# A change to a kernel

A Trainium2 kernel in raw Bass. Each change is traced through the code before it is run; then its result is given, and at the end why.

## The inputs

From the reference program:

~~~python
kernel_name = 'mk_seq_preln_d1_jaxref_r4_0ed402'
~~~

The reference program's inputs, by name, type and shape:

~~~text
L0_attn_x: float32 [4, 1024, 256]
L0_attn_Wq: float32 [256, 256]
L0_attn_bq: float32 [256]
L0_attn_Wk: float32 [256, 256]
L0_attn_bk: float32 [256]
L0_attn_Wv: float32 [256, 256]
L0_attn_bv: float32 [256]
L0_attn_Wo: float32 [256, 256]
L0_attn_bo: float32 [256]
L0_ffn_norm_weight: float32 [256]
L0_ffn_gate_weight: bfloat16 [8, 256]
L0_ffn_gate_bias: bfloat16 [8]
L0_ffn_mlp1_weight: bfloat16 [8, 512, 256]
L0_ffn_mlp1_bias: bfloat16 [8, 512]
L0_ffn_mlp2_weight: bfloat16 [8, 256, 256]
L0_ffn_mlp2_bias: bfloat16 [8, 256]
~~~

## The kernel

This version passes the check below. Parts that the changes do not touch are left out, as marked.

~~~python
from contextlib import ExitStack
import concourse.bass as bass
from concourse import mybir
FP32 = mybir.dt.float32
FP32R = mybir.dt.float32r
BF16 = mybir.dt.bfloat16
INT32 = mybir.dt.int32
ALU = mybir.AluOpType
ACT = mybir.ActivationFunctionType
AX_X = mybir.AxisListType.X
P = 128
B, L, E = 4, 1024, 256
H, HD = 16, 16
NE, TOPK, FI = 8, 2, 256
LIMIT, ALPHA, EPS = 7.0, 1.702, 1e-5
CT = E // P
TT = L // P
HG = 4
NG = H // HG
KT = L // P
STEPS = NG * KT
C = 512
NCH = L // C
TC = C // P
NF = 2 * NE
SROWS = 6 * HD
MROWS = 2
VW = HD + 1
SCALE = HD ** -0.5
SAFE_SCORE = 60.0
PRODUCTS = ((0, 3), (1, 2), (2, 1))
def looped(value):
    return not isinstance(value, int)
def block_kernel(nc, x, wqk, bqk, wv, bv, wo, bo, nw, gate, gate_b, w1, b1, w2, b2, rope, ident_in, heads_in, rank_in, ones_in,
                 out, safe_score=SAFE_SCORE):
    AT = {"x_next": 8, "stats1": 1, "rstd1": 1, "xn": 4, "xT0": 7, "xT1": 8, "qk0": 10, "qk1": 12, "qk2": 22,
          "qk3": 30, "rope": 2, "part1": 3, "length": 5, "part2": 7, "part3": 10, "v0": 37, "v1": 42, "gmax": 1,
          "guard": 4, "flag": 6, "x1_in": 0, "x1_b": 11, "wo0": 13, "wo1": 14, "stats2": 15, "rstd2": 16, "xc": 17, "ss":
          18, "ms": 18, "rrms": 20, "nf": 22, "nfT": 24, "logits": 26, "gates1": 26, "etop": 27, "gates2": 28,
# ... lines 40 to 42 left out
    PREP = {}
    POST = {}
    EXPERTS = {}
    def place(table, half, *stages):
        table.setdefault(divmod(half, 2), []).extend(stages)
    for st in ("x_next", "stats1", "rstd1", "xn"):
# ... lines 49 to 55 left out
        for st in ("rope", "part1", "length", "part2", "part3"):
            place(PREP, h + AT[st], (st, a))
    for st in ("gmax", "guard", "flag"):
        place(PREP, h + AT["length"] + AT[st], (st, 0))
    for st in ("x1_in", "x1_b", "stats2", "rstd2", "xc", "ss", "ms", "rrms", "nf", "nfT", "logits", "gates1", "etop",
               "gates2", "combT"):
# ... lines 62 to 72 left out
        h, after = (FFN0 + (i * 3 // 2 * 2 if PAIRED else 3 * i) for i in (f, f + 1))
        for st, off in (("tanh", TANH), ("hidden", HIDDEN), ("w2", W2AT), ("lo", LO)):
            place(EXPERTS, (after + off - 2) if off >= 2 else h + off, (st, f))
    h = FFN0 + ((NF + LAG - 1) * 3 // 2 * 2 if PAIRED else 3 * (NF + LAG - 1)) + 1
    FINAL = h // 2
    place(EXPERTS, h, ("final", 0))
    ORDER = ("down", "tanh", "hidden", "w2", "lo", "up", "final")
    for l in EXPERTS.values():
        l.sort(key=lambda e: (ORDER.index(e[0]), e[1]))
    HEAD = [("stats1", 0, 0), ("rstd1", 0, 0), ("xn", 0, 0), ("x_in", 0, 1), ("early", 0, 0), ("xT", 0, 0), ("xT", 1, 0)]
    for i in range(4 * NCH + 2):
        tile = [(j % 4, j // 4) for j in (i, i - 1, i - 2)]
        if i < 4 * NCH:
# ... lines 86 to 90 left out
        if i == 0:
            HEAD += [("stats1", 0, 1), ("rstd1", 0, 1)]
        if i == 1:
            HEAD += [("xn", 0, 1), ("x_next", 0, 1)]
        if i == 2:
            HEAD += [("weights", 0, 0)]
        if i % 4 == 3:
            HEAD += [("v", 0, i // 4), ("v", 1, i // 4)]
        if i == 3:
            HEAD += [("xT", 0, 1), ("xT", 1, 1)]
        if 1 <= i <= 4 * NCH:
            HEAD += [("part1", *tile[1])]
        if i < 4 * NCH:
            HEAD += [("sum", *tile[0])]
    HEAD += [("gmax", 0, 1), ("guard", 0, 1), ("flag", 0, 1)]
    HEAD_BANKS = 4
    FILLS = ("xT", "qk", "v", "length", "guard", "wo", "nfT", "logits", "combT", "b2")
    PREP_FILLS = sum(st in FILLS and st != "guard" for l in PREP.values() for st, _ in l)
    POST_FILLS = sum(st in FILLS for l in POST.values() for st, _ in l)
    class Beside:
        def at(self, base, b, n, prep, post):
            self.n, self.last = base, None
            if looped(base) or base:
                for step in range(STEPS):
                    for half in range(2):
                        for _ in self.stages(b, n, step, half, prep, post, False):
                            pass
                self.n = base
# ... lines 119 to 135 left out
        def head(self):
            made = []
            for st, a, n in HEAD:
                k = (self.n, made[-HEAD_BANKS] if len(made) >= HEAD_BANKS else None, True)
                if st in FILLS:
                    made.append((st, a, n))
                    self.n, self.last = self.n + 1, made[-1]
                yield st, a, 0, n, k
    ctx = ExitStack()
    with ctx:
        def sb(name, shape, dt):
            return ctx.enter_context(nc.sbuf_tensor(name, shape, dt))
        def ps(name, shape, dt):
            return ctx.enter_context(nc.psum_tensor(name, shape, dt))
        def sem(name):
            return ctx.enter_context(nc.semaphore(name))
        def scratch(name, shape, dt):
            return nc.dram_tensor(name, shape, dt, kind="Internal").ap()
        q_scr = scratch("q_scr", (B, NCH, 3, E, C), BF16)
        k_scr = scratch("k_scr", (B, 3, E, L), BF16)
        m_scr = scratch("m_scr", (B, MROWS, H, L), BF16)
        o_scr = scratch("o_scr", (B * NCH, NG, P, C), FP32)
        rec_scr = scratch("rec_scr", (B * NCH, NG, HG, C), FP32)
        wqk_sb = sb("wqk_sb", [P, CT, 2 * E], FP32)
        bqk_sb = sb("bqk_sb", [P, 4], FP32)
        wv_sb = sb("wv_sb", [P, CT, E], FP32)
        bv_sb = sb("bv_sb", [P, E], FP32)
        wo_sb = sb("wo_sb", [P, CT, E], FP32)
        bo_sb = sb("bo_sb", [P, E], FP32)
# ... lines 165 to 177 left out
        rank = sb("rank", [P, NE], FP32)
        half_pow = sb("half_pow", [P, TC], FP32)
        X = sb("X", [P, TC, E], FP32)
        xn = sb("xn", [P, TC, E], FP32)
        xnT = sb("xnT", [P, CT, C], FP32)
        qb = sb("qb", [P, 2, C], FP32)
        sw = sb("sw", [P, 2, C], FP32)
        rot = sb("rot", [P, 2, C], FP32)
# ... lines 186 to 188 left out
        V = sb("V", [P, KT, H, VW], FP32)
        Qs = sb("Qs", [P, 2, HG, C], BF16)
        Ks = sb("Ks", [P, 2, HG, L], BF16)
        probs = sb("probs", [P, 2, HG * C], FP32)
        O = sb("O", [P, 2, C], FP32)
        Op = sb("Op", [P, CT, C], FP32)
        rec_b = sb("rec_b", [P, C], FP32)
        sums_c = sb("sums_c", [P, 16], FP32)
        rec_c = sb("rec_c", [P, 16], FP32)
        Mt = sb("Mt", [H, MROWS, L], BF16)
        mx = sb("mx", [P, TT, H], FP32)
        X1s = sb("X1s", [P, 2, TC, E], FP32)
        xc = sb("xc", [P, 2, TC, E], BF16)
        nf = sb("nf", [P, TC, E], BF16)
        x2b = sb("x2b", [P, TC, E], BF16)
        nfT = sb("nfT", [P, CT, C], BF16)
        acc = sb("acc", [P, TC, E], FP32)
        combT = sb("combT", [2 * NE, C], FP32R)
# ... lines 207 to 214 left out
        act_sb = sb("act_sb", [P, 2, C], FP32)
        st1, st2 = sb("st1", [P, TC, 6], FP32), sb("st2", [P, TC, 6], FP32)
        mv1, mv2 = sb("mv1", [P, TC, 2], FP32), sb("mv2", [P, TC, 2], FP32)
        var1, rstd1, var2, rstd2, ss, ms, rrms, top1, top2, pickm, dtop, etop, w_1, w_2 = (
            sb(n, [P, TC], FP32) for n in ("var1", "rstd1", "var2", "rstd2", "ss", "ms", "rrms", "top1", "top2",
                                           "pickm", "dtop", "etop", "w_1", "w_2"))
# ... lines 221 to 230 left out
        S = ps("S", [P, 2, 2 * C], FP32)
        OP = ps("OP", [P, C], FP32)
        A = ps("A", [P, C], FP32)
        BB = ps("BB", [P, C], FP32)
        D = ps("D", [P, C], FP32)
        c_ld, c_late, c_set, c_set2, passed = (sem(n) for n in ("c_ld", "c_late", "c_set", "c_set2", "passed"))
        d_full = sem("d_full")
        x_ld, stat1, aggr1, var1_s, rstd1_s, xn_s, xnT_s = (
            sem(n) for n in ("x_ld", "stat1", "aggr1", "var1_s", "rstd1_s", "xn_s", "xnT_s"))
# ... lines 240 to 245 left out
        ex_mm, ex_red, ex_t, m_set, m_w, m_zero = (sem(n) for n in ("ex_mm", "ex_red", "ex_t", "m_set", "m_w", "m_zero"))
# ... lines 247 to 258 left out
        cb_s, fo_s, x2_s, out_w = sem("cb_s"), sem("fo_s"), sem("x2_s"), sem("out_w")
        N_LOADS, N_LATE = 6, 12
        N_CONST_SET2 = 5
        STACK = 16 * (2 * len(PRODUCTS) + 1)
        EX_STACK = 16 * 2 * len(PRODUCTS)
        GATES1, GATING = 13, 18
        PAIRS = 2 * STEPS
        x_v = x.rearrange("b (n t p) c -> (b n) p t c", p=P, t=TC)
        out_v = out.rearrange("b (n t p) c -> (b n) p t c", p=P, t=TC)
        def bank_of(filling):
            k, _, ahead = filling
            return (D, A, BB, OP)[k % HEAD_BANKS] if ahead else D
        def in_head(u):
            return not looped(u) and u < NCH
        def alone(u):
            return not looped(u) and u == B * NCH - 1
        def expert_banks(u, i):
            if alone(u):
                s_banks = [S[:, k // 2, C * (k % 2):C * (k % 2 + 1)] for k in range(4)]
                return (A[:, :], s_banks[0])[i % 2], (BB[:, :], s_banks[1])[i % 2], s_banks[2 + i % 2]
            return A[:, :], BB[:, :], D[:, :]
        def wait_apart(engine, *waits):
            for signal, value in waits:
                engine.wait_ge(signal, value)
                engine.sem_inc(passed, 1)
        FILLED0 = NCH * PREP_FILLS + 1
        FILLED1 = FILLED0 + NCH * PREP_FILLS + 1 + POST_FILLS
        LOOP_FILLS = NCH * (PREP_FILLS + POST_FILLS) + 1
# ... lines 287 to 294 left out
            def body(b, prep, base):
                beside.at(base, b - 1, NCH - 1, True, looped(b) or b >= 1)
                for n in range(NCH):
                    w = NCH * b + n
                    for s in range(STEPS):
                        def aside(place):
                            for now in beside.stages(b, n, s, place, prep, looped(b) or w >= 1, looped(b) or w >= 2):
                                stage(*now)
                        attend(b, n, s, prep, aside)
                if prep:
                    turn(b + 1)
# ... lines 306 to 318 left out
        def _(sp):
# ... lines 320 to 333 left out
            def stack(b, n, g, signal, shifts):
# ... lines 335 to 343 left out
                if shifts:
                    sp.dma_start(Qs[SROWS:SROWS + MROWS, g % 2, :, :],
                                 m_scr[b, :, HG * g:HG * (g + 1), C * n:C * (n + 1)]).then_inc(signal, 16)
            def flag_of(b):
                return sp.value_load(exact_flag[0:1, bass.ds(b, 1)], min_val=0, max_val=1)
            def stage(st, a, bb, n, filling):
                k, bank = filling[0], bank_of(filling)
                u = NCH * bb + n
                if st == "weights":
                    sp.wait_ge(c_set2, N_CONST_SET2)
                    for i in range(B):
                        sp.dma_start(m_scr[i].rearrange("r h t -> h r t"), Mt[:, :, :]).then_inc(m_zero, 16)
                elif st == "x_in" or st == "x_next" and u + 1 < B * NCH:
                    of = u if st == "x_in" else u + 1
                    if of:
                        sp.wait_ge(xn_s, TC * of)
                    sp.dma_start(X[:, :, :], x_v[bass.ds(of, 1)].rearrange("o p t c -> (o p) t c")).then_inc(x_ld, 16)
                elif st == "part3":
                    sp.wait_ge(qk_p3, 4 * u + a + 1)
                    ch = slice(P * (a % 2), P * (a % 2 + 1))
                    to = q_scr[bb, n, :, ch, :] if a < 2 else k_scr[bb, :, ch, C * n:C * (n + 1)]
                    sp.dma_start(to.rearrange("a p t -> p a t"), parts[:, a % 2, :, :]).then_inc(scr_w[a % 2], 16)
                elif st == "x1_in":
                    if looped(bb) or bb:
                        sp.wait_ge(acc_s, 2 * u)
                    sp.dma_start(X1s[:, n, :, :], x_v[bass.ds(u, 1)].rearrange("o p t c -> (o p) t c")).then_inc(x1_ld, 16)
                elif st == "final":
                    sp.wait_ge(x2_s, 2 * (u + 1))
                    sp.dma_start(out_v[bass.ds(u, 1)].rearrange("o p t c -> (o p) t c"), acc[:, :, :]).then_inc(out_w, 16)
            def output_way(b, n, g, kt, place):
                u = NCH * b + n
                G = NG * u + g
                if (kt, place) == (0, 1):
                    sp.wait_ge(o_ev, G + 1)
                    sp.dma_start(o_scr[bass.ds(u, 1), g].rearrange("o p t -> (o p) t"), O[:, g % 2, :]).then_inc(o_w, 16)
                if (kt, place) == (1, 1):
                    wait_apart(sp, (o_w, 16 * (G + 1)))
# ... lines 381 to 453 left out
        def _(pe):
            mm = nc.tensor.matmul
            def read_of(st, a, u):
                return {"xT": (xnT_s, 2 * u + a + 1), "qk": (qk_b, 4 * u + a + 1), "length": (nrm_red, 4 * u + a + 1),
                        "guard": (nsqa_s, u // NCH + 1), "v": (vn_s, 2 * u + a + 1), "wo": (x1_s, 2 * u + a + 1), "nfT": (nfT_s, u + 1),
                        "down": (m2_ev, 2 * (NF * u + a + 1)), "logits": (gating, GATING * u + 1), "combT": (combT_s, u + 1), "b2": (acc_s, 2 * u + a + 1)}[st]
            def stage(st, a, bb, n, filling):
# ... lines 461 to 464 left out
                if st == "weights":
                    pe.wait_ge(c_late, 16 * N_LATE)
                elif st == "early":
                    pe.wait_ge(c_set, 4)
                elif st == "xT":
                    pe.wait_ge(xn_s, TC * (u + 1))
                    for t in range(TC):
                        last = nc.tensor.transpose(bank[:, P * t:P * (t + 1)], xn[:, t, P * a:P * (a + 1)], ident[:, :])
                    last.then_inc(d_full, 1)
                elif st == "qk":
                    pe.wait_ge(xnT_s, 2 * (u + 1))
                    for c in range(CT):
                        last = mm(bank[:, :], wqk_sb[:, c, P * a:P * (a + 1)], xnT[:, c, :], start=c == 0, stop=c == CT - 1)
                    last.then_inc(d_full, 1)
                elif st == "length":
                    pe.wait_ge(qk_sq, 4 * u + a + 1)
                    mm(bank[:, :], same_head[:, :], sq[:, :], start=True, stop=True).then_inc(d_full, 1)
                elif st == "guard" and n == NCH - 1:
                    pe.wait_ge(nsq_s, bb + 1)
                    for t in range(2):
                        last = nc.tensor.transpose(bank[0:1, P * t:P * (t + 1)], nsq2[:, t:t + 1], ident[:, :])
                    last.then_inc(d_full, 1)
                elif st == "v":
                    for t in range(2):
                        for c in range(CT):
                            last = mm(bank[:, E * t:E * (t + 1)], xnT[:, c, P * (2 * a + t):P * (2 * a + t + 1)], wv_sb[:, c, :],
                                      start=c == 0, stop=c == CT - 1)
                    last.then_inc(d_full, 1)
                elif st == "wo":
                    pe.wait_ge(on_s, 2 * (u + 1))
                    for t in range(2):
                        tok = P * (2 * a + t)
                        for c in range(CT):
                            last = mm(bank[:, E * t:E * (t + 1)], Op[:, c, tok:tok + P], wo_sb[:, c, :],
                                      start=c == 0, stop=c == CT - 1)
                    last.then_inc(d_full, 1)
                elif st == "nfT":
                    pe.wait_ge(nf_s, TC * (u + 1))
                    for c in range(CT):
                        for t in range(TC):
                            last = nc.tensor.transpose(bank[:, :].bitcast(BF16)[:, C * c + P * t:C * c + P * (t + 1)],
                                                       nf[:, t, P * c:P * (c + 1)], identb[:, :])
                    last.then_inc(d_full, 1)
                elif st == "logits":
                    pe.wait_ge(nfT_s, u + 1)
# ... lines 510 to 570 left out
            def scores(b, n, s, j2):
                g, kt = divmod(s, KT)
                u = NCH * b + n
                if j2 == 0 and kt == 0:
                    pe.wait_ge(st_ld[g % 2], STACK * (2 * u + g // 2 + 1))
                if s or n or looped(b) or b:
                    pe.wait_ge(exp_done, PAIRS * u + 2 * s + j2 - 1)
                for i in range(2):
                    j = 2 * j2 + i
                    last = mm(S[:, j2, C * i:C * (i + 1)], Ks[0:SROWS + MROWS, g % 2, j, P * kt:P * (kt + 1)],
                              Qs[0:SROWS + MROWS, g % 2, j, :], start=True, stop=True)
                last.then_inc(s_done, 1)
            def values(b, n, s):
                g, kt = divmod(s, KT)
                u = NCH * b + n
                pe.wait_ge(exp_done, PAIRS * u + 2 * (s + 1))
                if n == 0 and g == 0:
                    pe.wait_ge(v_s, KT * b + kt + 1)
                if kt == 0 and (g or n or looped(b) or b):
                    pe.wait_ge(o_ev, NG * u + g)
                for j in range(HG):
                    last = mm(OP[32 * j:32 * j + VW, :], V[:, kt, HG * g + j, :], probs[:, s % 2, C * j:C * (j + 1)],
                              start=kt == 0, stop=kt == KT - 1)
                last.then_inc(av_done, 1)
            def attend(b, n, s, prep, aside, place=None):
                if aside is None:
                    return
                after = (b, n, s + 1) if s + 1 < STEPS else (b, n + 1, 0) if n + 1 < NCH else None
                if after:
                    scores(*after, 0)
                aside(0)
                if after:
                    scores(*after, 1)
                values(b, n, s)
                aside(1)
            def turn(b):
# ... lines 607 to 632 left out
                scores(b, 0, 0, 1)
            pe.wait_ge(c_ld, 16 * N_LOADS)
            run(pe, Beside(), stage, attend, lambda: pe.wait_ge(c_set2, N_CONST_SET2), turn)
        @block.scalar
        def _(act):
            def stage(st, a, bb, n, filling):
                k, bank = filling[0], bank_of(filling)
                u = NCH * bb + n
                if st == "xT" and a == 0:
                    act.wait_ge(d_full, k + 1)
                    nc.scalar.copy(xnT[:, 0, :], bank[:, :]).then_inc(xnT_s, 1)
                elif st == "qk":
                    act.wait_ge(d_full, k + 1)
                    if looped(u) or u or a >= 2:
                        act.wait_ge(qk_sw, 4 * u + a - 1)
                        act.wait_ge(qk_cos, 4 * u + a - 1)
                    nc.scalar.activation(qb[:, a % 2, :], bank[:, :], ACT.Identity, bias=bqk_sb[:, a:a + 1]).then_inc(qk_b, 1)
                elif st == "part1":
                    act.wait_ge(qk_rot, 4 * u + a + 1)
                    if looped(u) or u or a >= 2:
                        act.wait_ge(scr_w[a % 2], 32 * u + 16 * (a // 2))
                    nc.scalar.copy(parts[:, a % 2, 0, :], rot[:, a % 2, :]).then_inc(qk_p1, 1)
                    if looped(u) or u or a:
                        act.wait_ge(nrm_red, 4 * u + a)
                    nc.scalar.activation(sq[:, :], rot[:, a % 2, :], ACT.Square).then_inc(qk_sq, 1)
                elif st == "part2":
                    act.wait_ge(qk_r1, 4 * u + a + 1)
                    nc.scalar.copy(parts[:, a % 2, 1, :], sw[:, a % 2, :]).then_inc(qk_p2, 1)
                elif st == "ss":
                    for t in range(TC):
                        act.wait_ge(xc_s, TC * u + t + 1)
                        if t:
                            act.wait_ge(ss_s, TC * u + t)
                        nc.scalar.activation(sqs[:, :], xc[:, n, t, :], ACT.Square, accum_out=ss[:, t:t + 1]).then_inc(ss_s, 1)
                elif st == "nfT":
                    act.wait_ge(d_full, k + 1)
                    nc.scalar.copy(nfT[:, :, :].rearrange("p c t -> p (c t)"), bank[:, :].bitcast(BF16)).then_inc(nfT_s, 1)
                elif st == "etop":
                    act.wait_ge(dtop_s, u + 1)
                    nc.scalar.activation(etop[:, :], dtop[:, :], ACT.Exp).then_inc(etop_s, 1)
                elif st == "hidden" and alone(u):
                    upper_half(a, u)
                elif st == "tanh":
                    act.wait_ge(g_s, NF * u + a + 1)
                    if looped(u) or u or a >= 2:
                        act.wait_ge(act_s, NF * u + a - 1)
                    nc.scalar.activation(th_sb[:, a % 2, :], g_sb[:, a % 2, :], ACT.Tanh, scale=ALPHA / 2).then_inc(th_s, 1)
                    e, it = divmod(a, 2)
                    if it == 1 and (looped(u) or e + 2 < NE or u + 1 < B * NCH):
                        wait_apart(act, (m1_mm, 4 * NE * u + 4 * (e + 1)), (w2_s, NE * u + e + 1))
                        load_expert((e + 2) % NE)
            def upper_half(a, u):
                e, it = divmod(a, 2)
                act.wait_ge(act_s, NF * u + a + 1)
                if e >= 2:
                    act.wait_ge(m2_mm, NF * u + 2 * (e - 1))
                nc.scalar.copy(act_hi[:, e % 2, it, :], act_sb[:, a % 2, :]).then_inc(hi_s, 1)
            def load_expert(e):
                act.dma_start(W1[:, e % 2, :, :], w1[e]).then_inc(w1_ld[e % 2], 16)
                act.dma_start(W2b[:, e % 2, :], w2[e]).then_inc(w2_ld[e % 2], 16)
            def exps(b, n, s, j2):
                u = NCH * b + n
                act.wait_ge(s_done, PAIRS * u + 2 * s + j2 + 1)
                if j2 == 0 and (s >= 2 or n or looped(b) or b):
                    act.wait_ge(av_done, STEPS * u + s - 1)
                nc.scalar.activation(probs[:, s % 2, 2 * C * j2:2 * C * (j2 + 1)], S[:, j2, :], ACT.Exp,
                                     scale=SCALE).then_inc(exp_done, 1)
            def take_output(b, n, g):
                G = NG * (NCH * b + n) + g - 1
                act.wait_ge(av_done, KT * (G + 1))
                if looped(G) or G >= 2:
                    act.wait_ge(o_w, 16 * (G - 1))
                nc.scalar.copy(O[:, (g - 1) % 2, :], OP[:, :]).then_inc(o_ev, 1)
            def attend(b, n, s, prep, aside, place=None):
# ... lines 707 to 720 left out
                aside(1)
            act.wait_ge(c_ld, 16 * N_LOADS)
            for slot in range(2):
                load_expert(slot)
            run(act, Beside(), stage, attend, lambda: None, lambda b: None)
        @block.gpsimd
        def _(pool):
            tt = nc.gpsimd.tensor_tensor
            def stage(st, a, bb, n, filling):
                k, bank = filling[0], bank_of(filling)
                u = NCH * bb + n
                if st == "early":
                    pool.wait_ge(c_ld, 16 * N_LOADS)
                elif st == "rstd1":
                    pool.wait_ge(var1_s, u + 1)
                    tt(rstd1[:, :], var1[:, :], half_pow[:, :], ALU.pow).then_inc(rstd1_s, 1)
                elif st == "rope":
                    cols, q = slice(C * n, C * (n + 1)), a % 2
                    if not in_head(u):
                        pool.wait_ge(qk_b, 4 * u + a + 1)
                        pool.wait_ge(qk_r1, 4 * u + a - 1)
                        pool.wait_ge(qk_sq, 4 * u + a - 1)
                        tt(rot[:, q, :], qb[:, q, :], cos_sb[:, cols], ALU.mult).then_inc(qk_cos, 1)
                    pool.wait_ge(qk_sw, 4 * u + a + 1)
                    tt(sw[:, q, :], sw[:, q, :], sin_sb[:, cols], ALU.mult).then_inc(qk_sin, 1)
                    if not in_head(u):
                        pool.wait_ge(qk_cos, 4 * u + a + 1)
                        pool.wait_ge(qk_sin, 4 * u + a + 1)
                        tt(rot[:, q, :], rot[:, q, :], sw[:, q, :], ALU.add).then_inc(qk_rot, 1)
                elif st == "length":
                    pool.wait_ge(qk_p1, 4 * u + a + 1)
                    tt(sw[:, a % 2, :], rot[:, a % 2, :], parts[:, a % 2, 0, :], ALU.subtract).then_inc(qk_r1, 1)
                elif st == "x1_b":
                    wait_apart(pool, (x1_ld, 16 * (u + 1)))
                    tt(X1s[:, n, :, :], X1s[:, n, :, :], bo_sb[:, None, :].to_broadcast([P, TC, E]), ALU.add).then_inc(x1_b, 1)
                elif st == "rstd2":
                    pool.wait_ge(var2_s, u + 1)
                    tt(rstd2[:, :], var2[:, :], half_pow[:, :], ALU.pow).then_inc(rstd2_s, 1)
                elif st == "rrms":
                    pool.wait_ge(ms_s, u + 1)
                    tt(rrms[:, :], ms[:, :], half_pow[:, :], ALU.pow).then_inc(rrms_s, 1)
                elif st == "w2":
                    e, it = divmod(a, 2)
                    if it == 0:
                        wait_apart(pool, (w2_ld[e % 2], 16 * (4 * u + e // 2 + 1)))
                        if looped(u) or u or e >= 2:
                            wait_apart(pool, (m2_mm, NF * u + 2 * (e - 1)))
                        nc.gpsimd.tensor_scalar(W2[:, e % 2, :], W2b[:, e % 2, :], 1.0, 1.0, ALU.mult, ALU.mult).then_inc(w2_s, 1)
                elif st == "lo":
                    e, it = divmod(a, 2)
                    if looped(u) or u or e >= 2:
                        pool.wait_ge(m2_mm, NF * u + 2 * (e - 1))
                    pool.wait_ge(hi_s, NF * u + a + 1)
                    tt(act_lo[:, e % 2, it, :], act_sb[:, a % 2, :], act_hi[:, e % 2, it, :].bitcast(FP32),
                       ALU.subtract).then_inc(lo_s, 1)
            def attend(b, n, s, prep, aside, place=None):
                g, kt = divmod(s, KT)
                if kt == 5 and place in (None, 0) and g % 2 == 0 and s < STEPS \
                        and not (isinstance(b, int) and b == 0 and n == 0 and g == 0):
                    u, c = (NCH * b + n, 0) if g else (NCH * b + n - 1, 1)
                    if b is not B or g == 0:
                        pool.wait_ge(rec_r, 64 * (NG * u + 2 * (c + 1)))
                        pool.wait_ge(o_r, 64 * (NG * u + 2 * (c + 1)))
                        tt(Op[:, c, :], Op[:, c, :], rec_b[:, :], ALU.mult).then_inc(on_s, 1)
                if aside is not None:
                    aside(0)
                    aside(1)
            pool.wait_ge(c_set, 1)
            run(pool, Beside(), stage, attend, lambda: pool.wait_ge(c_late, 16 * N_LATE), lambda b: None)
        @block.vector
        def _(dve):
            v = nc.vector
            def norm_stats(src, st, mv, var, stat_s, aggr_s, var_s, u):
                for t in range(TC):
                    v.bn_stats(st[:, t, :], src[:, t, :]).then_inc(stat_s, 1)
                for t in range(TC):
                    wait_apart(dve, (stat_s, TC * u + t + 1))
                    v.bn_aggr(mv[:, t, :], st[:, t, :]).then_inc(aggr_s, 1)
                dve.wait_ge(aggr_s, TC * (u + 1))
                v.tensor_scalar(var[:, :], mv[:, :, 1], EPS, None, ALU.add).then_inc(var_s, 1)
            def stage(st, a, bb, n, filling):
                k, bank = filling[0], bank_of(filling)
                u = NCH * bb + n
                if st == "early":
                    v.memset(V[:, :, :, HD:VW], 1.0).then_inc(c_set, 1)
                    dve.wait_ge(c_ld, 16 * N_LOADS)
                    v.tensor_copy(same_head[:, :], same_head_f[:, :]).then_inc(c_set, 1)
                elif st == "weights":
                    dve.wait_ge(c_late, 16 * N_LATE)
                    v.memset(Mt[:, :, :], 0.0).then_inc(c_set2, 1)
                    v.tensor_copy(identb[:, :], ident[:, :]).then_inc(c_set2, 1)
                    v.tensor_copy(b1f[:, :, 0, :], b1_sb[:, :, 0, :]).then_inc(c_set2, 1)
                    v.tensor_scalar(b1f[:, :, 1, :], b1_sb[:, :, 1, :], 1.0, None, ALU.add).then_inc(c_set2, 1)
                    v.tensor_copy(b2f[:, :], b2_sb[:, :]).then_inc(c_set2, 1)
                    dve.wait_ge(c_set2, N_CONST_SET2)
                elif st == "stats1":
                    dve.wait_ge(x_ld, 16 * (u + 1))
                    norm_stats(X, st1, mv1, var1, stat1, aggr1, var1_s, u)
                elif st == "xn":
                    dve.wait_ge(rstd1_s, u + 1)
                    for t in range(TC):
                        v.tensor_scalar(xn[:, t, :], X[:, t, :], mv1[:, t, 0:1], rstd1[:, t:t + 1],
                                        ALU.subtract, ALU.mult).then_inc(xn_s, 1)
                elif st == "xT" and a == 1:
                    dve.wait_ge(d_full, k + 1)
                    v.tensor_copy(xnT[:, 1, :], bank[:, :]).then_inc(xnT_s, 1)
                elif st == "rope":
                    wait_apart(dve, (qk_b, 4 * u + a + 1), *([(qk_p3, 4 * u + a - 1)] if looped(u) or u or a >= 2 else []))
                    v.stream_shuffle(sw[:, a % 2, :], qb[:, a % 2, :], [r ^ HG for r in range(32)]).then_inc(qk_sw, 1)
                    if in_head(u):
                        dve.wait_ge(qk_b, 4 * u + a + 1)
# ... lines 832 to 835 left out
                elif st == "sum":
                    dve.wait_ge(qk_cos, 4 * u + a + 1)
                    dve.wait_ge(qk_sin, 4 * u + a + 1)
                    v.tensor_tensor(rot[:, a % 2, :], rot[:, a % 2, :], sw[:, a % 2, :], ALU.add).then_inc(qk_rot, 1)
                elif st == "part3":
                    dve.wait_ge(qk_p2, 4 * u + a + 1)
                    v.tensor_tensor(parts[:, a % 2, 2, :], sw[:, a % 2, :], parts[:, a % 2, 1, :], ALU.subtract).then_inc(qk_p3, 1)
                elif st == "length":
                    t, hf = divmod(a, 2)
                    dve.wait_ge(d_full, k + 1)
                    v.reduce_max(nsq[:, t, 2 * hf + n:2 * hf + n + 1], bank[:, :], AX_X).then_inc(nrm_red, 1)
                elif st == "gmax" and n == NCH - 1:
                    dve.wait_ge(nrm_red, 4 * (u + 1))
# ... lines 849 to 866 left out
                elif st == "wo":
                    dve.wait_ge(x1_b, u + 1)
                    dve.wait_ge(d_full, k + 1)
                    xh = X1s[:, n, 2 * a:2 * a + 2, :].rearrange("p t c -> p (t c)")
                    v.tensor_tensor(xh, bank[:, :], xh, ALU.add).then_inc(x1_s, 1)
                elif st == "stats2":
                    dve.wait_ge(x1_s, 2 * (u + 1))
                    norm_stats(X1s[:, n], st2, mv2, var2, stat2, aggr2, var2_s, u)
                elif st == "xc":
                    dve.wait_ge(rstd2_s, u + 1)
                    for t in range(TC):
                        v.tensor_scalar(xc[:, n, t, :], X1s[:, n, t, :], mv2[:, t, 0:1], rstd2[:, t:t + 1],
                                        ALU.subtract, ALU.mult).then_inc(xc_s, 1)
                elif st == "ms":
                    dve.wait_ge(ss_s, TC * (u + 1))
                    v.tensor_scalar(ms[:, :], ss[:, :], 1.0 / E, EPS, ALU.mult, ALU.add).then_inc(ms_s, 1)
                elif st == "nf":
                    dve.wait_ge(rrms_s, u + 1)
                    for t in range(TC):
                        v.scalar_tensor_tensor(nf[:, t, :], xc[:, n, t, :], rrms[:, t:t + 1], nw_sb[:, :],
                                               ALU.mult, ALU.mult).then_inc(nf_s, 1)
                elif st == "logits":
                    dve.wait_ge(d_full, k + 1)
                    v.tensor_tensor(lgb[:, :, :], bank[:, 0:TC * NE].rearrange("p (t e) -> p t e", e=NE),
                                    gate_b_sb[:, None, :].to_broadcast([P, TC, NE]), ALU.add).then_inc(gating, 1)
# ... lines 892 to 895 left out
                elif st == "combT":
                    dve.wait_ge(d_full, k + 1)
                    v.tensor_copy(combT[:, :], bank[0:2 * NE, :]).then_inc(combT_s, 1)
                elif st == "b2":
                    dve.wait_ge(d_full, k + 1)
                    if looped(u) or u:
                        dve.wait_ge(out_w, 16 * u)
                    v.tensor_copy(acc[:, 2 * a:2 * a + 2, :].rearrange("p t c -> p (t c)"), bank[:, :]).then_inc(acc_s, 1)
                elif st in ("up", "hidden", "down"):
                    expert(st, a, u)
                elif st == "final":
                    final(u, n)
            def chain(u, k):
                done = [k]
                def link(ins):
                    done[0] += 1
                    ins.then_inc(gating, 1)
                    dve.wait_ge(gating, GATING * u + done[0])
                    return done[0]
                return link
            def over_experts(x):
                return x[:, :, None].to_broadcast([P, TC, NE])
            def gates1(u):
                link = chain(u, 1)
                def first_of(onehot, logits, top):
                    link(v.reduce_max(top[:, :], logits, AX_X))
                    link(v.tensor_tensor(pick[:, :, :], logits, over_experts(top), ALU.is_equal))
                    link(v.tensor_tensor(pick[:, :, :], pick[:, :, :], rank[:, None, :].to_broadcast([P, TC, NE]), ALU.mult))
                    link(v.reduce_max(pickm[:, :], pick[:, :, :], AX_X))
                    return link(v.tensor_tensor(onehot[:, :, :], pick[:, :, :], over_experts(pickm), ALU.is_equal))
# ... lines 926 to 945 left out
            def expert(st, f, u):
# ... lines 947 to 966 left out
                if st == "hidden":
                    dve.wait_ge(th_s, n + 1)
                    v.scalar_tensor_tensor(th_sb[:, q, :], th_sb[:, q, :], 1.0, g_sb[:, q, :], ALU.add, ALU.mult).then_inc(t1_s, 1)
                    dve.wait_ge(t1_s, n + 1)
                    dve.wait_ge(l_s, n + 1)
                    if looped(u) or u or f >= 2:
                        dve.wait_ge(lo_s, n - 1)
                    v.scalar_tensor_tensor(act_sb[:, q, :], l_sb[:, q, :], 1.0 + LIMIT, th_sb[:, q, :],
                                           ALU.min, ALU.mult).then_inc(act_s, 1)
                    if not alone(u):
                        dve.wait_ge(act_s, n + 1)
                        if looped(u) or u or e >= 2:
                            dve.wait_ge(m2_mm, NF * u + 2 * (e - 1))
                        v.tensor_copy(act_hi[:, e % 2, it, :], act_sb[:, q, :]).then_inc(hi_s, 1)
            def final(u, n):
                accv, x1v = (t[:, :, :].rearrange("p t c -> p (t c)") for t in (acc, X1s[:, n]))
                cb, xcv = (t[:, :, :].rearrange("p t c -> p (t c)") for t in (x2b, xc[:, n]))
                dve.wait_ge(m2_ev, 2 * NF * (u + 1))
                v.tensor_copy(cb, accv).then_inc(cb_s, 1)
                dve.wait_ge(cb_s, u + 1)
                v.tensor_tensor(cb, cb, xcv, ALU.add).then_inc(fo_s, 1)
                dve.wait_ge(fo_s, u + 1)
                for hf in range(2):
                    r = slice(C * hf, C * (hf + 1))
                    v.tensor_tensor(accv[:, r], x1v[:, r], cb[:, r], ALU.add).then_inc(x2_s, 1)
            def move_v(b, kt):
                if looped(b) or b >= 0:
                    dve.wait_ge(av_done, NCH * STEPS * b + NCH * STEPS - KT + kt + 1)
                dve.wait_ge(vn_s, 4 * (b + 2))
                v.tensor_copy(V[:, kt, :, 0:HD], Vn[:, kt, :, :]).then_inc(v_s, 1)
            def attend(b, n, s, prep, aside, place=None):
                g, kt = divmod(s, KT)
                first = isinstance(b, int) and b == 0 and n == 0 and g == 0
                if b is not B or g == 0:
                    G = NG * (NCH * b + n) + g - 1
# ... lines 1002 to 1070 left out
def kernel(**inputs):
# ... lines 1072 to 1076 left out
    for name, a in {**layouts(_np, inputs), **constants(_np)}.items():
        a = _np.ascontiguousarray(a)
        arrays[f"in_{name}"] = a
        args[name] = nc.dram_tensor(f"in_{name}", a.shape, mybir.dt.from_np(a.dtype), kind="ExternalInput").ap()
    args["out"] = nc.dram_tensor("out_0", (B, L, E), FP32, kind="ExternalOutput").ap()
# ... lines 1082 to 1085 left out
~~~

## The check

Each version is built for the chip and then run in the instruction-level simulator with its race detector on. The run must end, and the outputs must be finite and agree with the reference within bounds. A version can fail by a data race, a semaphore race, a deadlock, NaN or inf, wrong values, a read of memory that it has not written, or a refusal by the build. The simulator fills memory that was never written with NaN and refuses most reads of bytes that still belong to an earlier tile. The race detector takes semaphore waits and drains, with what follows from them, as order. Queue order serves between TensorE's matmuls and transposes, except in the row-tile case below; on another engine it does not order a compute instruction's write after an earlier compute instruction's read, whatever the distance. It also counts as data races, when nothing orders them, two engines on one PSUM bank and 32-partition quadrant, reads included; two matmuls from different row tiles of one tiling mode into one bank and quadrant; and two Pool instructions in which different Q7 cores both read or both write the same 16 partitions, the cores being counted from each operand's start partition. A wait on an engine's compute instruction covers its earlier compute instructions. Most reads of SBUF or PSUM bytes last written under another tensor's name are refused, padding included.

## Change 1, to the kernel above

~~~diff
--- before.py
+++ after.py
@@ -33,7 +33,7 @@
     return not isinstance(value, int)
 def block_kernel(nc, x, wqk, bqk, wv, bv, wo, bo, nw, gate, gate_b, w1, b1, w2, b2, rope, ident_in, heads_in, rank_in, ones_in,
                  out, safe_score=SAFE_SCORE):
-    AT = {"x_next": 8, "stats1": 1, "rstd1": 1, "xn": 4, "xT0": 7, "xT1": 8, "qk0": 10, "qk1": 12, "qk2": 22,
+    AT = {"x_next": 12, "stats1": 1, "rstd1": 1, "xn": 4, "xT0": 7, "xT1": 9, "qk0": 10, "qk1": 12, "qk2": 22,
           "qk3": 30, "rope": 2, "part1": 3, "length": 5, "part2": 7, "part3": 10, "v0": 37, "v1": 42, "gmax": 1,
           "guard": 4, "flag": 6, "x1_in": 0, "x1_b": 11, "wo0": 13, "wo1": 14, "stats2": 15, "rstd2": 16, "xc": 17, "ss":
           18, "ms": 18, "rrms": 20, "nf": 22, "nfT": 24, "logits": 26, "gates1": 26, "etop": 27, "gates2": 28,
@@ -79,7 +79,7 @@
     ORDER = ("down", "tanh", "hidden", "w2", "lo", "up", "final")
     for l in EXPERTS.values():
         l.sort(key=lambda e: (ORDER.index(e[0]), e[1]))
-    HEAD = [("stats1", 0, 0), ("rstd1", 0, 0), ("xn", 0, 0), ("x_in", 0, 1), ("early", 0, 0), ("xT", 0, 0), ("xT", 1, 0)]
+    HEAD = [("stats1", 0, 0), ("rstd1", 0, 0), ("xn", 0, 0), ("x_in", 0, 1), ("early", 0, 0), ("split", 0, 0), ("xT", 0, 0), ("xT", 1, 0)]
     for i in range(4 * NCH + 2):
         tile = [(j % 4, j // 4) for j in (i, i - 1, i - 2)]
         if i < 4 * NCH:
@@ -91,13 +91,15 @@
         if i == 0:
             HEAD += [("stats1", 0, 1), ("rstd1", 0, 1)]
         if i == 1:
-            HEAD += [("xn", 0, 1), ("x_next", 0, 1)]
+            HEAD += [("xn", 0, 1)]
         if i == 2:
-            HEAD += [("weights", 0, 0)]
+            HEAD += [("weights", 0, 0), ("split", 1, 0)]
         if i % 4 == 3:
             HEAD += [("v", 0, i // 4), ("v", 1, i // 4)]
         if i == 3:
             HEAD += [("xT", 0, 1), ("xT", 1, 1)]
+        if i == 4:
+            HEAD += [("x_next", 0, 1)]
         if 1 <= i <= 4 * NCH:
             HEAD += [("part1", *tile[1])]
         if i < 4 * NCH:
@@ -156,9 +158,9 @@
         m_scr = scratch("m_scr", (B, MROWS, H, L), BF16)
         o_scr = scratch("o_scr", (B * NCH, NG, P, C), FP32)
         rec_scr = scratch("rec_scr", (B * NCH, NG, HG, C), FP32)
-        wqk_sb = sb("wqk_sb", [P, CT, 2 * E], FP32)
+        wqk_h, wqk_l = sb("wqk_h", [P, CT, 2 * E], FP32R), sb("wqk_l", [P, CT, 2 * E], FP32R)
         bqk_sb = sb("bqk_sb", [P, 4], FP32)
-        wv_sb = sb("wv_sb", [P, CT, E], FP32)
+        wv_h, wv_l = sb("wv_h", [P, CT, E], FP32R), sb("wv_l", [P, CT, E], FP32R)
         bv_sb = sb("bv_sb", [P, E], FP32)
         wo_sb = sb("wo_sb", [P, CT, E], FP32)
         bo_sb = sb("bo_sb", [P, E], FP32)
@@ -178,8 +180,8 @@
         rank = sb("rank", [P, NE], FP32)
         half_pow = sb("half_pow", [P, TC], FP32)
         X = sb("X", [P, TC, E], FP32)
-        xn = sb("xn", [P, TC, E], FP32)
-        xnT = sb("xnT", [P, CT, C], FP32)
+        xn = X
+        xnT_h, xnT_l = sb("xnT_h", [P, CT, C], FP32R), sb("xnT_l", [P, CT, C], FP32R)
         qb = sb("qb", [P, 2, C], FP32)
         sw = sb("sw", [P, 2, C], FP32)
         rot = sb("rot", [P, 2, C], FP32)
@@ -190,17 +192,19 @@
         Qs = sb("Qs", [P, 2, HG, C], BF16)
         Ks = sb("Ks", [P, 2, HG, L], BF16)
         probs = sb("probs", [P, 2, HG * C], FP32)
+        wqk_sb = probs[:, 0, 0:CT * 2 * E].rearrange("p (c n) -> p c n", c=CT)
+        wv_sb = probs[:, 1, 0:CT * E].rearrange("p (c n) -> p c n", c=CT)
         O = sb("O", [P, 2, C], FP32)
         Op = sb("Op", [P, CT, C], FP32)
         rec_b = sb("rec_b", [P, C], FP32)
         sums_c = sb("sums_c", [P, 16], FP32)
         rec_c = sb("rec_c", [P, 16], FP32)
-        Mt = sb("Mt", [H, MROWS, L], BF16)
+        Mt = sw[0:H, :, :].bitcast(BF16)
         mx = sb("mx", [P, TT, H], FP32)
         X1s = sb("X1s", [P, 2, TC, E], FP32)
         xc = sb("xc", [P, 2, TC, E], BF16)
         nf = sb("nf", [P, TC, E], BF16)
-        x2b = sb("x2b", [P, TC, E], BF16)
+        x2b = nf
         nfT = sb("nfT", [P, CT, C], BF16)
         acc = sb("acc", [P, TC, E], FP32)
         combT = sb("combT", [2 * NE, C], FP32R)
@@ -233,6 +237,7 @@
         A = ps("A", [P, C], FP32)
         BB = ps("BB", [P, C], FP32)
         D = ps("D", [P, C], FP32)
+        w_hi, w_lo, xnT_hs = sem("w_hi"), sem("w_lo"), sem("xnT_hs")
         c_ld, c_late, c_set, c_set2, passed = (sem(n) for n in ("c_ld", "c_late", "c_set", "c_set2", "passed"))
         d_full = sem("d_full")
         x_ld, stat1, aggr1, var1_s, rstd1_s, xn_s, xnT_s = (
@@ -265,6 +270,8 @@
         PAIRS = 2 * STEPS
         x_v = x.rearrange("b (n t p) c -> (b n) p t c", p=P, t=TC)
         out_v = out.rearrange("b (n t p) c -> (b n) p t c", p=P, t=TC)
+        def x_of(u):
+            return X1s[:, 1, :, :] if in_head(u) and u else X[:, :, :]
         def bank_of(filling):
             k, _, ahead = filling
             return (D, A, BB, OP)[k % HEAD_BANKS] if ahead else D
@@ -352,12 +359,13 @@
                 if st == "weights":
                     sp.wait_ge(c_set2, N_CONST_SET2)
                     for i in range(B):
-                        sp.dma_start(m_scr[i].rearrange("r h t -> h r t"), Mt[:, :, :]).then_inc(m_zero, 16)
-                elif st == "x_in" or st == "x_next" and u + 1 < B * NCH:
-                    of = u if st == "x_in" else u + 1
-                    if of:
-                        sp.wait_ge(xn_s, TC * of)
-                    sp.dma_start(X[:, :, :], x_v[bass.ds(of, 1)].rearrange("o p t c -> (o p) t c")).then_inc(x_ld, 16)
+                        sp.dma_start(m_scr[i].rearrange("r h t -> h r t"), act_sb[0:H, :, :].bitcast(BF16)).then_inc(m_zero, 16)
+                elif st == "x_in":
+                    to = x_of(u)
+                    sp.dma_start(to, x_v[bass.ds(u, 1)].rearrange("o p t c -> (o p) t c")).then_inc(x_ld, 16)
+                elif st == "x_next" and u + 1 < B * NCH:
+                    sp.wait_ge(xnT_s, 2 * (u + 1))
+                    sp.dma_start(x_of(u + 1), x_v[bass.ds(u + 1, 1)].rearrange("o p t c -> (o p) t c")).then_inc(x_ld, 16)
                 elif st == "part3":
                     sp.wait_ge(qk_p3, 4 * u + a + 1)
                     ch = slice(P * (a % 2), P * (a % 2 + 1))
@@ -472,9 +480,13 @@
                         last = nc.tensor.transpose(bank[:, P * t:P * (t + 1)], xn[:, t, P * a:P * (a + 1)], ident[:, :])
                     last.then_inc(d_full, 1)
                 elif st == "qk":
+                    if u == 0 and a == 0:
+                        pe.wait_ge(w_lo, 1)
                     pe.wait_ge(xnT_s, 2 * (u + 1))
                     for c in range(CT):
-                        last = mm(bank[:, :], wqk_sb[:, c, P * a:P * (a + 1)], xnT[:, c, :], start=c == 0, stop=c == CT - 1)
+                        for i, (w, xt) in enumerate(((wqk_h, xnT_h), (wqk_h, xnT_l), (wqk_l, xnT_h))):
+                            last = mm(bank[:, :], w[:, c, P * a:P * (a + 1)], xt[:, c, :],
+                                      start=c == 0 and i == 0, stop=c == CT - 1 and i == 2)
                     last.then_inc(d_full, 1)
                 elif st == "length":
                     pe.wait_ge(qk_sq, 4 * u + a + 1)
@@ -485,10 +497,14 @@
                         last = nc.tensor.transpose(bank[0:1, P * t:P * (t + 1)], nsq2[:, t:t + 1], ident[:, :])
                     last.then_inc(d_full, 1)
                 elif st == "v":
+                    if u == 0 and a == 0:
+                        pe.wait_ge(w_lo, 2)
                     for t in range(2):
+                        tok = P * (2 * a + t)
                         for c in range(CT):
-                            last = mm(bank[:, E * t:E * (t + 1)], xnT[:, c, P * (2 * a + t):P * (2 * a + t + 1)], wv_sb[:, c, :],
-                                      start=c == 0, stop=c == CT - 1)
+                            for i, (xt, w) in enumerate(((xnT_h, wv_h), (xnT_h, wv_l), (xnT_l, wv_h))):
+                                last = mm(bank[:, E * t:E * (t + 1)], xt[:, c, tok:tok + P], w[:, c, :],
+                                          start=c == 0 and i == 0, stop=c == CT - 1 and i == 2)
                     last.then_inc(d_full, 1)
                 elif st == "wo":
                     pe.wait_ge(on_s, 2 * (u + 1))
@@ -638,9 +654,13 @@
             def stage(st, a, bb, n, filling):
                 k, bank = filling[0], bank_of(filling)
                 u = NCH * bb + n
-                if st == "xT" and a == 0:
+                if st == "split":
+                    act.wait_ge(*((c_late, 16 * N_LATE) if a else (c_ld, 16 * N_LOADS)))
+                    full, high = ((wqk_sb, wqk_h), (wv_sb, wv_h))[a]
+                    nc.scalar.copy(high[:, :, :], full[:, :, :]).then_inc(w_hi, 1)
+                elif st == "xT":
                     act.wait_ge(d_full, k + 1)
-                    nc.scalar.copy(xnT[:, 0, :], bank[:, :]).then_inc(xnT_s, 1)
+                    nc.scalar.copy(xnT_h[:, a, :], bank[:, :]).then_inc(xnT_hs, 1)
                 elif st == "qk":
                     act.wait_ge(d_full, k + 1)
                     if looped(u) or u or a >= 2:
@@ -731,6 +751,12 @@
                 u = NCH * bb + n
                 if st == "early":
                     pool.wait_ge(c_ld, 16 * N_LOADS)
+                elif st == "split":
+                    if a:
+                        pool.wait_ge(c_late, 16 * N_LATE)
+                    full, high, low = ((wqk_sb, wqk_h, wqk_l), (wv_sb, wv_h, wv_l))[a]
+                    pool.wait_ge(w_hi, a + 1)
+                    tt(low[:, :, :], full[:, :, :], high[:, :, :].bitcast(FP32), ALU.subtract).then_inc(w_lo, 1)
                 elif st == "rstd1":
                     pool.wait_ge(var1_s, u + 1)
                     tt(rstd1[:, :], var1[:, :], half_pow[:, :], ALU.pow).then_inc(rstd1_s, 1)
@@ -807,7 +833,7 @@
                     v.tensor_copy(same_head[:, :], same_head_f[:, :]).then_inc(c_set, 1)
                 elif st == "weights":
                     dve.wait_ge(c_late, 16 * N_LATE)
-                    v.memset(Mt[:, :, :], 0.0).then_inc(c_set2, 1)
+                    v.memset(act_sb[:, :, :], 0.0).then_inc(c_set2, 1)
                     v.tensor_copy(identb[:, :], ident[:, :]).then_inc(c_set2, 1)
                     v.tensor_copy(b1f[:, :, 0, :], b1_sb[:, :, 0, :]).then_inc(c_set2, 1)
                     v.tensor_scalar(b1f[:, :, 1, :], b1_sb[:, :, 1, :], 1.0, None, ALU.add).then_inc(c_set2, 1)
@@ -815,16 +841,21 @@
                     dve.wait_ge(c_set2, N_CONST_SET2)
                 elif st == "stats1":
                     dve.wait_ge(x_ld, 16 * (u + 1))
-                    norm_stats(X, st1, mv1, var1, stat1, aggr1, var1_s, u)
+                    norm_stats(x_of(u), st1, mv1, var1, stat1, aggr1, var1_s, u)
                 elif st == "xn":
                     dve.wait_ge(rstd1_s, u + 1)
+                    source = x_of(u)
+                    if u == 1:
+                        dve.wait_ge(xnT_s, 2)
                     for t in range(TC):
-                        v.tensor_scalar(xn[:, t, :], X[:, t, :], mv1[:, t, 0:1], rstd1[:, t:t + 1],
+                        v.tensor_scalar(xn[:, t, :], source[:, t, :], mv1[:, t, 0:1], rstd1[:, t:t + 1],
                                         ALU.subtract, ALU.mult).then_inc(xn_s, 1)
-                elif st == "xT" and a == 1:
-                    dve.wait_ge(d_full, k + 1)
-                    v.tensor_copy(xnT[:, 1, :], bank[:, :]).then_inc(xnT_s, 1)
+                elif st == "xT":
+                    dve.wait_ge(xnT_hs, 2 * u + a + 1)
+                    v.tensor_tensor(xnT_l[:, a, :], bank[:, :], xnT_h[:, a, :].bitcast(FP32), ALU.subtract).then_inc(xnT_s, 1)
                 elif st == "rope":
+                    if n == 0 and bb and a < 2:
+                        dve.wait_ge(m_w, 16 * bb)
                     wait_apart(dve, (qk_b, 4 * u + a + 1), *([(qk_p3, 4 * u + a - 1)] if looped(u) or u or a >= 2 else []))
                     v.stream_shuffle(sw[:, a % 2, :], qb[:, a % 2, :], [r ^ HG for r in range(32)]).then_inc(qk_sw, 1)
                     if in_head(u):
@@ -969,6 +1000,8 @@
                     v.scalar_tensor_tensor(th_sb[:, q, :], th_sb[:, q, :], 1.0, g_sb[:, q, :], ALU.add, ALU.mult).then_inc(t1_s, 1)
                     dve.wait_ge(t1_s, n + 1)
                     dve.wait_ge(l_s, n + 1)
+                    if n < 2:
+                        dve.wait_ge(m_zero, 16 * B)
                     if looped(u) or u or f >= 2:
                         dve.wait_ge(lo_s, n - 1)
                     v.scalar_tensor_tensor(act_sb[:, q, :], l_sb[:, q, :], 1.0 + LIMIT, th_sb[:, q, :],
~~~

### Trace

1. Hunks in order.
- AT: x_next moves 8 to 12, xT1 moves 8 to 9.
- HEAD: `split` (0, then 1) is added, and x_next moves to i == 4.
- Weights: `wqk_h/l`, `wv_h/l` (FP32R) are allocated. The fp32 `wqk_sb`, `wv_sb` become views of `probs`.
- `xn = X`; `xnT` splits into `xnT_h`, `xnT_l`.
- `Mt` becomes a view of `sw`; `x2b = nf`.
- Semaphores `w_hi`, `w_lo`, `xnT_hs` are added.
- `x_of(u)` gives `X1s[:, 1]` for u = 1, else `X`.
- SP: the zero DMA reads `act_sb`; x_in loses its wait; x_next waits on `xnT_s`.
- PE: qk and v run three products, with `w_lo` waits.
- ACT: `split` copy, and both xT halves into `xnT_h`.
- Pool: `split` subtraction.
- DVE: memset of `act_sb`, xn from `x_of`, xT subtraction, waits on `m_w` and `m_zero`.

2. Space per partition. Weights: wqk goes 4 to 8 KiB and wv 2 to 4, so +6. xn is -4, xnT +4, Mt -4, x2b -2. The net is 0 bytes, so space is unchanged.

3. `wqk_sb` in `probs`. The view is 2*512 = 1024 elements of `probs[:, 0]`; `wv_sb` is 512 of `probs[:, 1]`. Could exps overwrite them before Pool has read them? Exps waits on `s_done`, which PE raises after the head's qk and v, and those ran behind `pe.wait_ge(w_lo, 1)` and `pe.wait_ge(w_lo, 2)`. Pool's `split` increments `w_lo` and itself waited on `w_hi` from ACT. Both readers are ordered before exps. The tensor name is `probs` throughout.

4. Split operands. ACT rounds to FP32R, and Pool subtracts SBUF operands into FP32R, as `act_lo` does; no PSUM operand reaches Pool. DVE's `xnT_l` subtraction has one PSUM input and one SBUF input. The Trainium skill's PSUM page allows one PSUM tensor input for a VectorE instruction.

5. Banks at xT. ACT reads the bank, increments `xnT_hs`, and DVE waits `2 * u + a + 1` before reading the same bank. So the two readers do not overlap. PE's refill goes by `"xT": (xnT_s, 2 * u + a + 1)`, now the later reader. The next unit's ACT write of `xnT_h` waits on `d_full`, and the head places xT of unit 1 after v of unit 0, so PE's earlier reads are covered.

6. Accumulation. For v the two 256-column halves share a bank, and each group starts with `c == 0 and i == 0` and ends before the other starts. Nothing resumes after the second clear, so partial sums survive.

7. `xn = X`. For u = 0, DVE writes X in place after `rstd1_s`, which follows `var1_s`, so the bn_stats reads are covered. For u = 1, the source is `X1s[:, 1]` and the target is X; `dve.wait_ge(xnT_s, 2)` is met only after both xT halves of unit 0, hence after PE's transposes. The DMA for unit 2 into X waits `xnT_s` at 4, which follows PE's transposes of unit 1. X is ordered.

8. `X1s[:, 1]` is later loaded by x1_in for u = 1 with no wait at bb = 0. SP has by then passed x_next's `sp.wait_ge(xnT_s, 2 * (u + 1))` at u = 1, and DVE's xn reads precede that xT. That overwrite is ordered.

9. `act_sb`. DVE memsets all 128 partitions, `c_set2` still reaches 5, and SP reads 16 partitions after it. The hidden stage's first two writes wait `m_zero` at 64, the full total of four DMAs. This closes.

10. Tests such as `u == 0`, `n < 2` and `bb and a < 2`: the passing code already evaluates `if of:` and `u + 1 < B * NCH` on values of the same kind.

11. `Mt` in `sw`, `x2b` in `nf`: the writer of Mt, and the place of "final" relative to nf, are in lines left out. The new `m_w` wait at 16*bb for the first two tiles of a batch fits one DMA per turn. No fault can be shown from the printed lines.

12. `x_ld`. Previously x_in executed `if of: sp.wait_ge(xn_s, TC * of)` with of = 1: the second load was issued only at `xn_s` 4. DVE's xn came behind `dve.wait_ge(x_ld, 16 * (u + 1))`, so the first load's 16 were in and waited for. Now x_in issues `sp.dma_start(to, ...).then_inc(x_ld, 16)` with no printed wait. Is any other order left between the loads? In HEAD, stats1, rstd1 and xn have no SP branch, so x_in is SP's first head work. The load of unit 0 is not printed, but stats1 for u = 0 needs 16 on `x_ld` from it.

13. Following that: DVE waits for 16 while two DMAs may each be adding up to 16 to the same semaphore. Eight from one and eight from the other meet it, or sixteen from the second alone. Separate destinations (X and `X1s[:, 1]`) remove the memory conflict between the loads but not this. The Trainium skill's DMA page says that, with two DMAs in flight on one semaphore, such a wait can pass before the earlier has landed, and that completion is not FIFO per issuing engine. The wait for 16 thus has no unique set of increments. The x_next increments are different: unit 2's load waits `xnT_s` 4, after stats1 of unit 1 had waited 32.

14. Weighing. The removed x_in wait is the earliest trouble: it concerns DVE's first input wait, independent of later schedule. The aliases of step 11 are later and only possible. A hidden SP wait for unit 0's load would close step 12, but no printed line supplies one. The forecast is a semaphore race on `x_ld` at stats1 of unit 0.

Verdict before the run: it fails with a semaphore race (chance of passing: 33 in 100).

### Result

The version failed with a semaphore race.

~~~text
SemaphoreRace: SP (I-71) increments semaphore 109:x_ld from 16 to 32 and is not ordered after DVE (I-14046)'s wait for it >= 16, which can be met by SP (I-52) (incremented it to 16) and also by this update: on hardware the wait may pass after either.
~~~

## Trying a fix

Steps 12 and 13 found this. I-52 is the load of unit 0 and I-71 the `x_in` load of unit 1; DVE I-14046 is the wait for 16 in `stats1`. A repair can order I-71's increment after that wait or after I-52's sixteen increments. SP waiting for `x_ld` at 16 in `x_in` does the latter without restoring the dependence on `xn_s`.

~~~diff
--- before.py
+++ after.py
@@ -363,4 +363,5 @@
                 elif st == "x_in":
                     to = x_of(u)
+                    sp.wait_ge(x_ld, 16 * u)
                     sp.dma_start(to, x_v[bass.ds(u, 1)].rearrange("o p t c -> (o p) t c")).then_inc(x_ld, 16)
                 elif st == "x_next" and u + 1 < B * NCH:
~~~

HEAD has `x_in` only with u = 1, so SP waits for 16, which only unit 0's load can supply; its issue precedes this wait, so no cycle forms. The later `x_next` loads wait on `xnT_s`, which DVE raises after its own `x_ld` wait. No counts or space change. The remaining risk is a fault hidden so far, chiefly the aliases of `sw` and `nf`, whose other users are partly left out. Chance of passing: 80 in 100.

The patched version failed with a data race.

~~~text
RaceCondition: Single-core race (core 0)
WRITE(nf) without proper synchronization with prior op READ(nf) which is DVE instruction #369, but this WRITE is only synchronized with DVE instructions through #368.
Prior Instruction I-15164 : DVE TensorTensor wait:S[fo_s]>=1 out=[dt.float32@acc_set:[[1024, 128], [1, 512]]] in=[dt.float32@X1s_set:[[2048, 128], [1, 512]], dt.bfloat16@nf_set:[[1024, 128], [1, 512]]] op=AluOpType.add  update:S[x2_s]++1
[cut]
~~~

### A second try, on top of the first

The first fault is gone: the run passes the `x_ld` waits and shows another that it hid. Prior read I-15164 (#369) is an addition into `acc` by `final`, reading `x2b`, now `nf`. Its wait for `fo_s` at 1 places it in unit 0, and covers DVE only through #368. The cut message does not name the writer. It is likely the `nf` stage of unit 1: that stage waits only for `rrms_s`, whose chain from `ms_s` says nothing of a later `final`. With `x2b = nf` from change 1, DVE queue order alone separates that read from the write. Each `final` adds 2 to `x2_s`, so `nf` of unit u needs `x2_s` at 2 * u, which covers both halves. Waiting there keeps the alias and its 2 KiB saving.

~~~diff
--- before.py
+++ after.py
@@ -915,4 +915,6 @@
                 elif st == "nf":
                     dve.wait_ge(rrms_s, u + 1)
+                    if looped(u) or u:
+                        dve.wait_ge(x2_s, 2 * u)
                     for t in range(TC):
                         v.scalar_tensor_tensor(nf[:, t, :], xc[:, n, t, :], rrms[:, t:t + 1], nw_sb[:, :],
~~~

Finals of units 0 to u - 1 supply exactly 2 * u increments, so their reads of `nf` finish before unit u overwrites it. Only DVE increments `x2_s`, hence no semaphore race. If the placement put `final` of unit u - 1 after `nf` of unit u, the wait would deadlock, but the message shows the read preceding the write. The last unit's placement, and `Mt` in `sw` in later batches, rest on lines left out. Chance of passing: 80 in 100.

The patched version passed the check.

The pass confirms that both waits together satisfy the check, though not on a chip; no run tested the `nf` wait without the `x_in` wait. The patch cures both faults. It gives up overlap between the first two loads of `x`, while the aliases and the split stay. Naming I-52 as unit 0's load and `nf` of unit 1 as the writer were inferences from left-out lines, which the pass supports without naming either instruction.

## Why change 1 failed

For a wait for at least a count, a later increment is safe when it is ordered after the wait, or after the increments that the wait counted. Here it was ordered after neither. The Trainium skill's DMA page gives the physical reason: the engines of one DMA finish independently, and two DMAs in flight on one semaphore can fill the count before the earlier has landed. A chip could therefore be harmed: `bn_stats` could read an unfinished `X`.

In the passing kernel, `xn_s` at 4 stood behind DVE's wait for 16.

The second fault falls under the check's rule that queue order on DVE does not order a write after an earlier read. Before the change `x2b` had its own bytes, so a write of `nf` could not touch what `final` read. Under `x2b = nf` the reads in `final` must be finished before the next write of `nf`, and a wait on `x2_s` supplies that.

The trace in hindsight. Steps 12 and 13 decided the first failure. The space sum recounts to 0 bytes.

Step 11 stopped too early. The printed `final` reads `nf`'s bytes under `x2b = nf`, while the printed `nf` stage had no wait on `x2_s`. Whether `final` falls between the `ms` and `nf` stages depends on lines left out, so the trace could have named the missing wait but not proved the race. Step 10's view of these tests was partly inference; the patched version was built and ran to the end with those tests in it.

To carry over. When a load moves to a fresh buffer and its old wait is dropped, check whether that wait also kept two DMAs on one semaphore apart. When two names come to share one buffer, check that each write of one is ordered after the earlier reads of the other by a wait or a drain, or by what follows from them. This holds between compute instructions of one engine too, except that queue order serves between TensorE's matmuls and transposes, outside two matmuls from different row tiles of one tiling mode into one bank and quadrant.
